# A change to a kernel

A Trainium2 kernel in raw Bass. Each change is traced through the code before it is run; then its result is given, and at the end why.

## The inputs

From the reference program:

~~~python
kernel_name = 'mk_decoder_preln_d2_seqx_r8_6d664f'
~~~

The reference program's inputs, by name, type and shape:

~~~text
x: float32 [2, 512, 128]
ctx_768: float32 [2, 77, 96]
L0_attn_cons_vec: float32 [16]
L0_attn_Wq: float32 [128, 128]
L0_attn_bq: float32 [128]
L0_attn_Wk: float32 [128, 128]
L0_attn_bk: float32 [128]
L0_attn_Wv: float32 [128, 128]
L0_attn_bv: float32 [128]
L0_attn_cg_W: float32 [128, 16]
L0_attn_cg_b: float32 [16]
L0_attn_am_W: float32 [16, 16]
L0_attn_am_b: float32 [16]
L0_attn_ca_Win: float32 [128, 384]
L0_attn_ca_bin: float32 [384]
L0_attn_ca_Wout: float32 [128, 128]
L0_attn_ca_bout: float32 [128]
L0_attn_mc_Win: float32 [128, 384]
L0_attn_mc_bin: float32 [384]
L0_attn_mc_Wout: float32 [128, 128]
L0_attn_mc_bout: float32 [128]
L0_attn_Wo: float32 [128, 128]
L0_attn_bo: float32 [128]
L0_xattn_Wq: float32 [128, 128]
L0_xattn_bq: float32 [128]
L0_xattn_Wk: float32 [96, 128]
L0_xattn_bk: float32 [128]
L0_xattn_Wv: float32 [96, 128]
L0_xattn_bv: float32 [128]
L0_xattn_Wo: float32 [128, 128]
L0_xattn_bo: float32 [128]
L0_ffn_centroids: float32 [8, 128]
L0_ffn_routing_bias: float32 [8]
L0_ffn_Wfc_r: float32 [8, 512, 128]
L0_ffn_Wproj_r: float32 [8, 128, 512]
L0_ffn_Wfc_sh: float32 [2, 512, 128]
L0_ffn_Wproj_sh: float32 [2, 128, 512]
L1_attn_qkv_w: float32 [384, 128]
L1_attn_qkv_b: float32 [384]
L1_attn_proj_w: float32 [128, 128]
L1_attn_proj_b: float32 [128]
L1_xattn_Wq: float32 [128, 128]
L1_xattn_bq: float32 [128]
L1_xattn_Wk: float32 [96, 128]
L1_xattn_bk: float32 [128]
L1_xattn_Wv: float32 [96, 128]
L1_xattn_bv: float32 [128]
L1_xattn_W1: float32 [128, 256]
L1_xattn_b1: float32 [256]
L1_xattn_W2: float32 [256, 128]
L1_xattn_b2: float32 [128]
L1_ffn_Wg: float32 [16, 128]
L1_ffn_W1: float32 [16, 128, 128]
L1_ffn_W2: float32 [16, 64, 128]
L1_ffn_Ws1: float32 [128, 256]
L1_ffn_Ws2: float32 [128, 128]
~~~

## The kernel

This version passes the check below. Parts that the changes do not touch are left out, as marked.

~~~python
from contextlib import ExitStack
import numpy as np
import concourse.bass as bass
from concourse import mybir
F32 = mybir.dt.float32
BF16 = mybir.dt.bfloat16
F32R = mybir.dt.float32r
ALU = mybir.AluOpType
ACT = mybir.ActivationFunctionType
AX = mybir.AxisListType
P = 128
D = 128
NB, S = 2, 512
NT = NB * S // P
TPB = S // P
# ... lines 16 to 43 left out
    def __init__(self, K, tag, banks=(0, 1)):
        self.K, self.tag, self.banks = K, tag, banks
# ... lines 46 to 54 left out
        K, nc = self.K, self.K.nc
        nc.scalar.activation(K.warm[:, :], K.eps[:, :], ACT.Sqrt)
    def stats(self, dve, b):
        K, nc = self.K, self.K.nc
# ... lines 59 to 64 left out
        K, nc = self.K, self.K.nc
# ... lines 66 to 73 left out
        K, nc = self.K, self.K.nc
# ... lines 75 to 81 left out
        K, nc = self.K, self.K.nc
# ... lines 83 to 87 left out
        K, nc = self.K, self.K.nc
# ... lines 89 to 95 left out
        K, nc = self.K, self.K.nc
# ... lines 97 to 110 left out
    def __init__(self, q, k, v, rows, heads, hd, b, key_tiles, q0, k0, out, scale, width, mparts, after=()):
# ... lines 112 to 114 left out
        self.after = after
# ... lines 116 to 176 left out
class Attention:
# ... lines 178 to 183 left out
    def __init__(self, K, tag, jobs, lead, lead_blocks, probs, osb, negmax, prologue=(), extras=None, held=(), evacuate_on_vector=False,
                 busy=(0, 0, 7)):
        self.evacuate_on_vector = evacuate_on_vector
        self.K, self.jobs, self.lead, self.lead_blocks = K, jobs, lead, lead_blocks
# ... lines 188 to 300 left out
        before = self.free_at[step][0]
# ... lines 302 to 313 left out
    def tensor(self, pe):
        K, nc, ps = self.K, self.K.nc, self.K.ps
        for step in self.order:
            kind, u, i = step
            if kind == "K":
                keep_busy(K, i, u)
# ... lines 320 to 384 left out
        nc, ps = self.K.nc, self.K.ps
# ... lines 386 to 436 left out
        nc, ps = self.K.nc, self.K.ps
# ... lines 438 to 485 left out
        self.K, self.items, self.slots, self.bank = K, items, slots, bank
# ... lines 487 to 527 left out
        K, nc, it = self.K, self.K.nc, self.items[n]
        bank = self.bank(n)
# ... lines 530 to 538 left out
        K, nc, it = self.K, self.K.nc, self.items[n]
# ... lines 540 to 566 left out
        K, nc, it = self.K, self.K.nc, self.items[n]
        bank = self.bank(n)
# ... lines 569 to 666 left out
def keep_busy(K, bank, count):
    for _ in range(count):
        K.nc.tensor.matmul(K.ps[:, bank, 3 * P:4 * P], K.squares[:, 0, :], K.squares[:, 1, :], start=True, stop=True,
                           skip_group_check=True)
def turn_tiles(nc, pe, K, src, bank0, ready, sem, first=0, count=NT):
# ... lines 672 to 689 left out
        K = Kernel()
        K.nc = nc
        K.sem = Sems(nc, ctx)
        def sb(name, shape, dt=F32, where=ctx):
            return where.enter_context(nc.sbuf_tensor(name, shape, dt))
        K.ps = ctx.enter_context(nc.psum_tensor("ps", [P, 8, 512], F32))
        K.x_tok = sb("x_tok", [P, NT, D])
        K.h_ft = sb("h_ft", [P, NB * S])
        K.xn = sb("xn", [P, NT, D])
        K.stats = sb("stats", [P, NT, 6])
        K.mv = sb("mv", [P, NT, 2])
        K.std = sb("std", [P, 2, NT])
        K.eps = sb("eps", [P, 1])
        K.warm = sb("warm", [P, 1])
        K.ident = sb("ident", [P, P])
        K.inv = sb("inv", [P, 64])
        K.by_strip = sb("columns_by_strip", [P, len(COLUMNS)])
        K.gate = sb("gate", [P, HALF])
# ... lines 708 to 716 left out
        K.squares = squares_sb
# ... lines 718 to 801 left out
        K, nc, ps, bank = self.K, self.K.nc, self.K.ps, self.bank_of.get(step)
# ... lines 803 to 848 left out
        K, nc = self.K, self.K.nc
# ... lines 850 to 1061 left out
            summed(nc.vector.tensor_tensor(gate_bias[:, :], gate_bias[:, :], col_at["L0_attn_cg_b"], ALU.add))
            dve.wait_ge(ln.turned, NT)
            nc.vector.tensor_copy(K.h_ft[:, HALF:2 * HALF], K.ps[:, ln.banks[1], :]).then_inc(ln.h_by_dve, 1)
            dve.wait_ge(made_v, 5)
            att.weight_chain = Chain(dve, K.sem("weights_quantised"))
            att.vector(dve)
def attention_block(nc, att):
    with nc.Block() as block:
        @block.sync
        def _(sp):
            att.sync(sp)
        @block.scalar
        def _(act):
            att.scalar(act)
        @block.tensor
        def _(pe):
            att.tensor(pe)
        @block.vector
        def _(dve):
            att.vector(dve)
def add_product(nc, dve, K, bank0, bias_row, done, added):
    for b in range(NB):
        tiles = K.x_tok[:, b * TPB:(b + 1) * TPB, :]
        nc.vector.tensor_tensor(tiles, tiles, bias_row.unsqueeze(1).broadcast_to([P, TPB, D]),
                                ALU.add).then_inc(added, 1)
    for b in range(NB):
        dve.wait_ge(added, NB + b)
        dve.wait_ge(done, TPB * (b + 1))
        tiles = K.x_tok[:, b * TPB:(b + 1) * TPB, :]
        nc.vector.tensor_tensor(tiles, tiles, K.ps[:, bank0 + b, :].rearrange("p (t d) -> p t d", d=D),
                                ALU.add).then_inc(added, 1)
def cross_attention_wide(K, sb, st, W, col, row, A, y_ft, tok_a, ft_a, late, ffn0_loaded, rest_loaded):
    nc = K.nc
    wfc, wproj, w1, w2, ws1, ws2, xw1, xw2 = late
    NK = CTX_LEN
    qx = sb("qx", [P, NB * S], F32, st)
    kx = sb("kx", [P, NB * NK], F32, st)
    vx = sb("vx", [NK, NB, D], F32, st)
    sx = sb("sx", [P, NT, NK], F32, st)
    px = sb("px", [NK, NB * S], F32, st)
    st8 = sb("st8", [P, 3, NT], F32, st)
    ln = LayerNorm(K, "ln1")
    n = {k: K.sem("x0_" + k) for k in ("kv_done", "k_out", "v_out", "q_done", "q_out", "s_done", "max_done",
                                       "shifted", "exp_done", "sum_done", "inverted", "normed", "turned", "p_out",
                                       "o_done", "o_out", "y_done", "added")}
    scale = 16.0 ** -0.5
    with nc.Block() as block:
        @block.sync
        def _(sp):
            sp.dma_start(wfc[:, :, :], A["L0_ffn_Wfc"]).then_inc(ffn0_loaded, 16)
            sp.dma_start(wproj[:, :, :], A["L0_ffn_Wproj"]).then_inc(ffn0_loaded, 16)
            sp.dma_start(w1[:, :, :], A["L1_ffn_W1"]).then_inc(rest_loaded, 16)
            sp.dma_start(w2[:, :, :], A["L1_ffn_W2"]).then_inc(rest_loaded, 16)
            sp.dma_start(ws1[:, :], A["L1_ffn_Ws1"]).then_inc(rest_loaded, 16)
            sp.dma_start(ws2[:, :], A["L1_ffn_Ws2"]).then_inc(rest_loaded, 16)
            sp.dma_start(xw1[:, :], A["L1_xattn_W1"]).then_inc(rest_loaded, 16)
            sp.dma_start(xw2[:, :, :], A["L1_xattn_W2"]).then_inc(rest_loaded, 16)
        @block.tensor
        def _(pe):
            nc.tensor.matmul(K.ps[:, 7, 0:NB * NK], W["L0_xattn_Wk"][:, :], y_ft[:, :], start=True,
                             stop=True).then_inc(n["kv_done"], 1)
            for b in range(NB):
# ... lines 1124 to 1134 stand in the diff
                    pe.wait_ge(n["q_out"], i // TPB + 1)
# ... lines 1136 to 1152 stand in the diff
                                 skip_group_check=True).then_inc(n["y_done"], 1)
        @block.scalar
        def _(act):
            act.wait_ge(n["kv_done"], 1)
            nc.scalar.activation(kx[:, :], K.ps[:, 7, 0:NB * NK], ACT.Identity,
                                 bias=col["L0_xattn_bk"]).then_inc(n["k_out"], 1)
            ln.scalar(act)
            for b in range(NB):
                act.wait_ge(n["q_done"], b + 1)
                nc.scalar.activation(qx[:, b * S:(b + 1) * S], K.ps[:, 2 + b, :], ACT.Identity,
                                     bias=col["L0_xattn_bq"]).then_inc(n["q_out"], 1)
            for b in range(NB):
                act.wait_ge(n["shifted"], b + 1)
                tiles = sx[:, b * TPB:(b + 1) * TPB, :]
                nc.scalar.activation(tiles, tiles, ACT.Exp, scale=scale).then_inc(n["exp_done"], 1)
            for b in range(NB):
                act.wait_ge(n["turned"], TPB * (b + 1))
                nc.scalar.copy(px[:, b * S:(b + 1) * S], K.ps[0:NK, b, :]).then_inc(n["p_out"], 1)
            for b in range(NB):
                act.wait_ge(n["o_done"], b + 1)
                nc.scalar.copy(ft_a[:, b * S:(b + 1) * S], K.ps[:, 2 + b, :]).then_inc(n["o_out"], 1)
        @block.vector
        def _(dve):
            ln.vector(dve)
            dve.wait_ge(n["kv_done"], 3)
            nc.vector.tensor_tensor(vx[:, :, :], K.ps[0:NK, 6, 0:NB * D].rearrange("p (b d) -> p b d", b=NB),
                                    row["L0_xattn_bv"][0:NK, :].unsqueeze(1).broadcast_to([NK, NB, D]),
                                    ALU.add).then_inc(n["v_out"], 1)
            for b in range(NB):
                t = slice(b * TPB, (b + 1) * TPB)
                scores = K.ps[:, 4 + b, 0:TPB * NK].rearrange("p (t k) -> p t k", k=NK)
                dve.wait_ge(n["s_done"], TPB * (b + 1))
                nc.vector.tensor_reduce(st8[:, 0, t], scores, AX.X, ALU.max).then_inc(n["max_done"], 1)
                dve.wait_ge(n["max_done"], b + 1)
                nc.vector.tensor_tensor(sx[:, t, :], scores, st8[:, 0, t].unsqueeze(2).broadcast_to([P, TPB, NK]),
                                        ALU.subtract).then_inc(n["shifted"], 1)
            for b in range(NB):
                t = slice(b * TPB, (b + 1) * TPB)
                dve.wait_ge(n["exp_done"], b + 1)
                nc.vector.tensor_reduce(st8[:, 1, t], sx[:, t, :], AX.X, ALU.add).then_inc(n["sum_done"], 1)
                dve.wait_ge(n["sum_done"], b + 1)
                nc.vector.reciprocal(st8[:, 2, t], st8[:, 1, t]).then_inc(n["inverted"], 1)
                dve.wait_ge(n["inverted"], b + 1)
                nc.vector.tensor_tensor(sx[:, t, :], sx[:, t, :],
                                        st8[:, 2, t].unsqueeze(2).broadcast_to([P, TPB, NK]),
                                        ALU.mult).then_inc(n["normed"], 1)
            add_product(nc, dve, K, 4, row["L0_xattn_bo"], n["y_done"], n["added"])
def top2(nc, dve, K, sb, st, tag, E, keys):
    chain = Chain(dve, K.sem(tag + "_top2"))
    down = sb(tag + "_down", [P, NT, E], F32, st)
    hit = sb(tag + "_hit", [P, NT, E], F32, st)
    best = sb(tag + "_best", [P, NT], F32, st)
    hot = [sb(f"{tag}_hot{i}", [P, NT, E], F32, st) for i in range(2)]
    for e in range(E):
        chain(nc.vector.memset(down[:, :, e:e + 1], float(E - e)))
    def run():
        wide = best[:, :].unsqueeze(2).broadcast_to([P, NT, E])
        for i in range(2):
            chain(nc.vector.tensor_reduce(best[:, :], keys, AX.X, ALU.max))
            chain(nc.vector.tensor_tensor(hit[:, :, :], keys, wide, ALU.is_equal))
            chain(nc.vector.tensor_tensor(hit[:, :, :], hit[:, :, :], down[:, :, :], ALU.mult))
            chain(nc.vector.tensor_reduce(best[:, :], hit[:, :, :], AX.X, ALU.max))
# ... lines 1215 to 1270 left out
        self.K, self.W, self.row, self.y_ft = K, W, row, y_ft
# ... lines 1272 to 1290 left out
        K, nc, keys = self.K, self.K.nc, NB * CTX_LEN
# ... lines 1292 to 1298 left out
        K, nc = self.K, self.K.nc
# ... lines 1300 to 1305 left out
        pool.wait_ge(self.n["first"], 1)
        self.K.nc.gpsimd.tensor_tensor(self.parts[:, LOW, :], self.full[:, :], as_f32(self.parts[:, HIGH, :]),
                                       ALU.subtract).then_inc(self.n["second"], 1)
    def values(self, dve, bank):
        K, nc = self.K, self.K.nc
        dve.wait_ge(self.n["made"], self.MADE)
        dve.wait_ge(self.n["first"], 1)
        bias = self.row["L1_xattn_bv"][0:CTX_LEN, :].rearrange("p (h d) -> p h d", d=8)
        for b in range(NB):
            product = K.ps[0:CTX_LEN, bank, 256 + b * D:256 + (b + 1) * D]
            nc.vector.tensor_tensor(self.v[0:CTX_LEN, b, 0, :, 0:8], product.rearrange("p (h d) -> p h d", d=8), bias,
                                    ALU.add).then_inc(self.n["v_out"], 1)
    def load(self, sp):
        n, loads = self.n, 0
        sp.wait_ge(n["made"], 5)
        for c, (_, part) in enumerate(PASSES):
            sp.wait_ge(n[("first", "second")[part]], 1)
            for j in range(4):
                for b in range(NB):
                    sp.dma_start(as_f32(self.k[32 * j + c:32 * j + 32:4, :, j, b * CTX_PAD:b * CTX_PAD + CTX_LEN]),
                                 as_f32(self.parts[32 * j:32 * j + 32, part, b * CTX_LEN:(b + 1) * CTX_LEN])) \
                        .then_inc(n["stacked"], 16)
                    loads += 1
        sp.wait_ge(n["stacked"], 16 * loads)
def experts_gelu(K, sb, st, W, routing_b, wfc, wproj, ffn0_loaded, nc, Q, X, weights, columns_sb):
    E, NS, FT = 8, 2, 4
    ln = LayerNorm(K, "ln2")
    SLOTS, LAG, WS = 6, 3, 3
    hid = sb("hid", [P, SLOTS, 512], F32, st)
    h2 = sb("h2", [P, 2, NB * S], F32R, st)
    wfc2 = sb("wfc2", [P, WS, 2, 512], F32R, st)
    comb = sb("comb", [P, NT, E], F32, st)
    raw = sb("raw", [P, NT, E], F32, st)
    rs = sb("rs", [P, NT, E], F32, st)
    keys = sb("keys", [P, NT, E], F32, st)
    tmp = sb("tmp", [P, NT, E], F32, st)
    g2 = sb("g2", [P, 6, NT], F32, st)
    n = {k: K.sem("f0_" + k) for k in ("raw_done", "biased", "sig1", "sig2", "gathered", "e_done", "comb_ready",
                                       "h_high", "h_low", "w_high", "w_low", "fc_done", "gelu_done", "hid_used",
                                       "residual", "y_read", "constants", "bias_turned", "bias_out", "wT_turned",
                                       "wT_out", "ends")}
    next_ln = LayerNorm(K, "ln3", banks=(6, 7))
    bias0 = COLUMNS.index("L1_attn_bq")
    order = list(range(E, E + NS)) + list(range(E))
    work = [(e, b) for e in order[:-2] for b in range(NB)] + [(e, b) for b in range(NB) for e in order[-2:]]
    final = {b: max(g for g, w in enumerate(work) if w[1] == b) for b in range(NB)}
    before = {g: max([p for p in range(g) if work[p][1] == b], default=None) for g, (_, b) in enumerate(work)}
    M = FT * len(work)
    PER = FT * NB
    ROUTING_AT = 2 * FT
    BIAS_AT = 4 * FT
    CROSS_AT = 6 * FT
    def y_bank(g):
        return g % 2
    def cut_high(act, k):
        if k >= WS:
            act.wait_ge(n["fc_done"], PER * (k - WS + 1))
        nc.scalar.copy(wfc2[:, k % WS, HIGH, :], wfc[:, order[k], :]).then_inc(n["w_high"], 1)
    def cut_low(eng, ops, k):
        eng.wait_ge(n["w_high"], k + 1)
        ops.tensor_tensor(wfc2[:, k % WS, LOW, :], wfc[:, order[k], :], as_f32(wfc2[:, k % WS, HIGH, :]),
                          ALU.subtract).then_inc(n["w_low"], 1)
# ... lines 1368 to 1379 stand in the diff
                if m < NB * FT and m % FT == 0:
                    pe.wait_ge(n["h_low"], b + 1)
                if m >= 4:
                    pe.wait_ge(n["gelu_done"], m - 3)
                if m % FT == 0:
                    pe.wait_ge(n["w_low"], k + 1)
                f = (m % FT) * P
                three_passes(nc, K.ps[:, 2 + m % 4, :], lambda a: wfc2[:, k % WS, a, f:f + P],
                             lambda a: h2[:, a, b * S:(b + 1) * S], True, True).then_inc(n["fc_done"], 1)
            def proj(m):
                g, f = m // FT, m % FT
                e = work[g][0]
                pe.wait_ge(n["gelu_done"], m + 1)
                if f == 0 and g >= 2:
                    pe.wait_ge(n["y_read"], g - 1)
                for i in range(TPB):
                    last = nc.tensor.matmul(K.ps[:, y_bank(g), i * P:(i + 1) * P], hid[:, m % SLOTS, i * P:(i + 1) * P],
                                            wproj[:, FT * e + f, :], start=(f == 0 and i == 0), stop=(f == FT - 1),
                                            skip_group_check=True)
                last.then_inc(n["hid_used"], 1)
            for m in range(M + LAG):
                if m < M:
                    fc(m)
                if m == BIAS_AT:
                    for a in range(3):
                        nc.tensor.transpose(K.ps[0:1, 6, a * P:(a + 1) * P], columns_sb[:, bias0 + a:bias0 + a + 1],
                                            K.ident[:, :]).then_inc(n["bias_turned"], 1)
                if m == BIAS_AT + 4:
                    pe.wait_ge(n["bias_out"], 3)
                    for a in range(WeightQuant.COUNT):
                        nc.tensor.transpose(K.ps[:, 6, a * P:(a + 1) * P], weights.out[:, a, :], K.ident[:, :]) \
                            .then_inc(n["wT_turned"], 1)
                if m == CROSS_AT:
                    pe.wait_ge(n["comb_ready"], 1)
                    X.project(pe, 7)
                if m == M:
                    pe.wait_ge(n["wT_out"], 3)
                    next_ln.turn(pe, 0)
                if m >= LAG:
                    proj(m - LAG)
            pe.wait_ge(X.n["first"], 1)
            pe.wait_ge(X.n["v_out"], NB)
            pe.wait_ge(n["gelu_done"], M)
            pe.wait_ge(n["constants"], 11)
            Q.bias_first(K)
            next_ln.turn(pe, 1)
        @block.scalar
        def _(act):
            def strip_order(tile, source):
                return (tile.rearrange("p (j g d) -> p j g d", j=4, g=4),
                        source.rearrange("p (d g j) -> p j g d", g=4, j=4))
            act.wait_ge(ffn0_loaded, 32)
            cut_high(act, 0)
            ln.scalar(act)
            ln.wait(act)
            for b in range(NB):
                nc.scalar.copy(h2[:, HIGH, b * S:(b + 1) * S], K.h_ft[:, b * S:(b + 1) * S]).then_inc(n["h_high"], 1)
            cut_high(act, 1)
            act.wait_ge(n["biased"], 1)
            nc.scalar.activation(rs[:, :, :], raw[:, :, :], ACT.Sigmoid).then_inc(n["sig1"], 1)
            nc.scalar.activation(keys[:, :, :], tmp[:, :, :], ACT.Sigmoid).then_inc(n["sig2"], 1)
            for m in range(M):
# ... lines 1442 to 1600 left out
        self.K = K
# ... lines 1602 to 1614 left out
        self.K, self.bank, self.n, self.tops, self.ones = K, bank, 2 * w, tops, ones
# ... lines 1616 to 1620 left out
        K, nc, n = self.K, self.K.nc, self.n
        pe.wait_ge(self.reduced, 1)
        nc.tensor.transpose(K.ps[0:n, self.bank, 0:P], ends, K.ident[:, :]).then_inc(self.turned, 1)
        pe.wait_ge(self.diagonal, 1)
        nc.tensor.matmul(K.ps[:, self.bank, P:P + n], self.ones[0:n, :], self.tops[0:n, 1:1 + n], start=True,
                         stop=True, skip_group_check=True).then_inc(self.spread, 1)
    def vector(self, dve, chain):
        K, nc, n = self.K, self.K.nc, self.n
        dve.wait_ge(self.turned, 1)
        chain(nc.vector.tensor_reduce(self.tops[0:n, 0:1], K.ps[0:n, self.bank, 0:P], AX.X, ALU.max))
        nc.vector.tensor_scalar(self.tops[0:n, 1:1 + n], K.ident[0:n, 0:n], self.tops[0:n, 0:1], None, ALU.mult) \
            .then_inc(self.diagonal, 1)
        dve.wait_ge(self.spread, 1)
        return K.ps[:, self.bank, P:P + n]
def quantised_attention(K, sb, st, row, Q, tok_a, ft_a, nc):
    T = NB * S
    q = sb("q_strips", [P, 4, T], BF16, st)
    k = sb("k_strips", [P, 4, T], BF16, st)
    t = sb("qkv_scaled", [P, 3, T], F32, st)
    ints = sb("ints", [P, 2, T], BF16, st)
    x_scaled = sb("x_scaled", [P, T], F32, st)
    xq = sb("xq", [P, T], F32R, st)
    w_high = sb("wq_high", [P, 2, D], F32R, st)
    w_low = sb("wq_low", [P, 2, D], F32R, st)
    w_v = sb("wq_v", [P, D], F32, st)
    o_ints = sb("o_ints", [P, NT, D], BF16, st)
    x_range = Ranges(nc, sb("x_range", [P, 6, 1], F32, st), 1)
    qkv_range = Ranges(nc, sb("qkv_range", [P, 6, 3], F32, st), 3)
    out_range = Ranges(nc, sb("out_range", [P, 6, 1], F32, st), 1)
    tops = sb("tops", [6, 7], F32, st)
    score_scale = sb("score_scale", [P, 1], F32, st)
    mparts = sb("mparts_q", [4, 3, 2, 512], BF16, st)
    n = {x: K.sem("q1_" + x) for x in ("x_scale", "x_quant", "w_high", "w_low", "w_v", "q_done", "k_done", "v_done",
                                       "reduced", "ranges", "q_scaled", "k_scaled", "v_scaled", "k_first", "q_ints0", "k_ints0", "q_ints1", "k_ints1",
                                       "v_ints", "v_ready", "first_strip", "strips", "score_scale", "o_scaled",
                                       "o_ints", "o_turned", "o_out0", "o_out1", "bias_added", "y_done", "added")}
    spread_qkv = Spread(K, "q1_qkv", 0, 3, tops, Q.ones)
    spread_out = Spread(K, "q1_out", 0, 1, tops, Q.ones)
    BANK = Q.BANK
    def half(b):
        return slice(b * S, (b + 1) * S)
    jobs = []
    for b in range(NB):
        for g in range(4):
            for first, count in [(0, 2), (2, 2)] if g == b == 0 else [(0, 4)]:
                jobs.append(StripJob(q, k, Q.v, g, b, tok_a, score_scale, mparts, first, count))
    jobs[0].after = [(n["first_strip"], 2), (n["q_scaled"], 2), (n["v_scaled"], 2)]
    for u in range(2, len(jobs)):
        jobs[u].after = [(n["strips"], 2 * (u - 1))]
    jobs[0].after_b = [(n["k_first"], 1), (n["k_scaled"], 1), (n["v_scaled"], 2)]
    for b in range(NB):
        jobs[5 * b].after_v = [(n["v_ready"], b + 1)]
    att = QuantAttention(K, "attq", jobs, 2, 8, *attention_buffers(sb, "q", st), evacuate_on_vector=True,
                         busy=(12, 2, 1))
    def strip_of(ops, which, g, b):
        return ops.tensor_scalar((q, k)[which][:, g, half(b)], ints[:, which, half(b)], Q.low(which, g),
                                 Q.high(which, g), ALU.max, ALU.min)
    with nc.Block() as block:
        @block.tensor
        def _(pe):
            for b in range(NB):
# ... lines 1682 to 1687 stand in the diff
                    pe.wait_ge(n["x_quant"], b + 1)
                    nc.tensor.matmul(K.ps[:, BANK[a] + b, :], w_high[:, a, :], xq[:, half(b)], start=False, stop=False,
                                     skip_group_check=True)
                    pe.wait_ge(n["w_low"], 1)
                    nc.tensor.matmul(K.ps[:, BANK[a] + b, :], w_low[:, a, :], xq[:, half(b)], start=False, stop=True,
                                     skip_group_check=True).then_inc((n["q_done"], n["k_done"])[a], 1)
            pe.wait_ge(n["w_v"], 1)
            for b in range(NB):
                for i in range(TPB):
                    tokens = slice(b * S + i * P, b * S + (i + 1) * P)
                    last = nc.tensor.matmul(K.ps[:, BANK[2] + b, i * P:(i + 1) * P], as_f32(xq[:, tokens]), w_v[:, :],
                                            start=False, stop=True, skip_group_check=True)
                last.then_inc(n["v_done"], 1)
# ... lines 1701 to 1706 stand in the diff
                                 Q.ident[:, :], start=True, stop=True, skip_group_check=True) \
# ... lines 1708 to 1713 stand in the diff
        @block.scalar
        def _(act):
            act.wait_ge(n["x_scale"], 1)
            scale = x_range.column(Ranges.SCALE)
            nc.scalar.activation(w_high[:, :, :], Q.wT[:, 0:2, :], ACT.Identity, scale=scale).then_inc(n["w_high"], 1)
            nc.scalar.activation(w_v[:, :], Q.wT[:, 2, :], ACT.Identity, scale=scale).then_inc(n["w_v"], 1)
            act.wait_ge(n["ranges"], 1)
            for a, b in ((0, 0), (0, 1), (1, 1), (2, 0), (2, 1)):
                nc.scalar.activation(t[:, a, half(b)], K.ps[:, BANK[a] + b, :], ACT.Identity, bias=Q.round[:, :],
                                     scale=qkv_range.column(Ranges.INV, a)) \
                    .then_inc((n["q_scaled"], n["k_scaled"], n["v_scaled"])[a], 1)
            nc.scalar.activation(K.warm[:, :], K.eps[:, :], ACT.Exp)
            act.wait_ge(n["score_scale"], 1)
            att.scalar(act)
            act.wait_ge(n["o_turned"], TPB)
            nc.scalar.copy(ft_a[:, half(0)], K.ps[:, 4, :]).then_inc(n["o_out0"], 1)
        @block.vector
        def _(dve):
            chain = Chain(dve, K.sem("q1_chain"))
            ends = x_range.tile[:, 0:2, 0]
            chain(nc.vector.scalar_tensor_tensor(out=ends, in0=Q.ends[:, :, 0], scalar=0.0, in1=Q.ends[:, :, 1],
                                                 op0=ALU.max, op1=ALU.max))
            chain(x_range.follow_ints(chain))
            nc.vector.engine_nop().then_inc(n["x_scale"], 1)
            chain(x_range.scaled(nc.vector, x_scaled[:, half(0)], K.h_ft[:, half(0)]))
            x_range.ints(nc.vector, xq[:, half(0)], x_scaled[:, half(0)]).then_inc(n["x_quant"], 1)
            dve.wait_ge(n["w_high"], 1)
            nc.vector.scalar_tensor_tensor(out=w_low[:, :, :], in0=Q.wT[:, 0:2, :], scalar=x_range.column(Ranges.SCALE),
                                           in1=as_f32(w_high[:, :, :]), op0=ALU.mult, op1=ALU.subtract) \
                .then_inc(n["w_low"], 1)
            chain(x_range.scaled(nc.vector, x_scaled[:, half(1)], K.h_ft[:, half(1)]))
            x_range.ints(nc.vector, xq[:, half(1)], x_scaled[:, half(1)]).then_inc(n["x_quant"], 1)
            for a in range(3):
                dve.wait_ge((n["q_done"], n["k_done"], n["v_done"])[a], 2)
                last = qkv_range.reduce(chain, K.ps[:, BANK[a]:BANK[a] + 2, :].rearrange("p b t -> p (b t)"), a)
                if a < 2:
                    chain(last)
            last.then_inc(spread_qkv.reduced, 1)
            ends = spread_qkv.vector(dve, chain).rearrange("p (e a) -> p e a", e=2)
            chain(nc.vector.tensor_scalar(qkv_range.tile[:, 0:2, :], ends, 0.0, None, ALU.max))
            qkv_range.follow_ints(chain).then_inc(n["ranges"], 1)
            dve.wait_ge(n["ranges"], 1)
            qkv_range.scaled(nc.vector, t[:, 1, half(0)], K.ps[:, BANK[1], :], 1).then_inc(n["k_first"], 1)
            dve.wait_ge(n["k_first"], 1)
            qkv_range.ints(nc.vector, ints[:, 1, half(0)], t[:, 1, half(0)], 1).then_inc(n["k_ints0"], 1)
            dve.wait_ge(n["q_scaled"], 1)
            qkv_range.ints(nc.vector, ints[:, 0, half(0)], t[:, 0, half(0)], 0).then_inc(n["q_ints0"], 1)
            dve.wait_ge(n["k_ints0"], 1)
            strip_of(nc.vector, 1, 0, 0).then_inc(n["first_strip"], 1)
            dve.wait_ge(n["q_ints0"], 1)
            strip_of(nc.vector, 0, 0, 0).then_inc(n["first_strip"], 1)
            nc.vector.tensor_scalar(score_scale[:, :], qkv_range.column(Ranges.SCALE, 0),
                                    qkv_range.column(Ranges.SCALE, 1), 8.0 ** -0.5, ALU.mult, ALU.mult) \
                .then_inc(n["score_scale"], 1)
            att.vector(dve)
            dve.wait_ge(*att.free_at["T", len(jobs) - 1, 0][1])
            flat = tok_a[:, :, :].rearrange("p t d -> p (t d)")
            out_range.reduce(chain, flat).then_inc(spread_out.reduced, 1)
            for b in range(NB):
                tiles = K.x_tok[:, b * TPB:(b + 1) * TPB, :]
                nc.vector.tensor_tensor(tiles, tiles, row["L1_attn_proj_b"].unsqueeze(1).broadcast_to([P, TPB, D]),
# ... lines 1775 to 1793 left out
                                               op1=ALU.add).then_inc(n["added"], 1)
        @block.gpsimd
        def _(pool):
            def values(b):
                pool.wait_ge(n["v_scaled"], b + 1)
                tile = t[:, 2, half(b)]
                qkv_range.ints(nc.gpsimd, tile, tile, 2).then_inc(n["v_ints"], 1)
                pool.wait_ge(n["v_ints"], b + 1)
                nc.gpsimd.tensor_scalar(Q.v[:, b, :, :, 0:8], tile.rearrange("p (t h d) -> p t h d", t=TPB, d=8),
                                        qkv_range.column(Ranges.SCALE, 2), None, ALU.mult).then_inc(n["v_ready"], 1)
            def strips(g, b):
                for which in range(2):
                    strip_of(nc.gpsimd, which, g, b).then_inc(n["strips"], 1)
            pool.wait_ge(n["first_strip"], 2)
            strips(1, 0)
            values(0)
            strips(2, 0)
            strips(3, 0)
            for a, scaled, done in ((0, (n["q_scaled"], 2), n["q_ints1"]), (1, (n["k_scaled"], 1), n["k_ints1"])):
                pool.wait_ge(*scaled)
                qkv_range.ints(nc.gpsimd, ints[:, a, half(1)], t[:, a, half(1)], a).then_inc(done, 1)
            pool.wait_ge(n["q_ints1"], 1)
            pool.wait_ge(n["k_ints1"], 1)
            strips(0, 1)
            values(1)
            for g in range(1, 4):
                strips(g, 1)
        @block.sync
        def _(sp):
            att.sync(sp)
def cross_attention_heads(K, sb, st, W, col, row, X, tok_a, ft_a, xw1, xw2, rest_loaded, nc):
    NK = CTX_LEN
    ln = LayerNorm(K, "ln4")
    relu = sb("relu_x", [P, 2, NB * S], F32, st)
    q_high = sb("q_high_x", [P, NB * S], F32R, st)
    q_low = sb("q_low_x", [P, NB * S], F32R, st)
    mparts = sb("mparts_x", [4, 5, 2, 512], F32R, st)
    s = {k: [K.sem(f"x1_{k}{b}") for b in range(NB)] for k in ("projected", "high", "low", "stacked")}
    bias = X.bias("L1_xattn_bq")
    jobs = [CrossJob(X.q, X.k, X.v, 32, list(range(g, g + 4)), 8, b, [(0, NK)], b * S, b * CTX_PAD, tok_a, 8.0 ** -0.5,
                     32, mparts) for b in range(NB) for g in (0, 4, 8, 12)]
    for b in range(NB):
        jobs[4 * b].after = [(s["stacked"][b], 48)]
    att = Attention(K, "attx", jobs, 4, 6, *attention_buffers(sb, "x", st), busy=(6, 2, 7))
    def half(b):
        return slice(b * S, (b + 1) * S)
    def low_part(dve, b):
        dve.wait_ge(s["high"][b], 1)
        nc.vector.scalar_tensor_tensor(out=q_low[:, half(b)], in0=K.ps[:, 4 + b, :], scalar=bias,
                                       in1=as_f32(q_high[:, half(b)]), op0=ALU.add, op1=ALU.subtract) \
            .then_inc(s["low"][b], 1)
    def load(eng, b, which):
        for c in which:
            part = PASSES[c][0]
            eng.wait_ge(s[("high", "low")[part]][b], 1)
            eng.dma_start(as_f32(X.q[c::4, :, half(b)]), as_f32((q_high, q_low)[part][:, half(b)])) \
                .then_inc(s["stacked"][b], 16)
    with nc.Block() as block:
        @block.sync
        def _(sp):
            load(sp, 0, (0, 2))
            load(sp, 1, (0, 1, 2))
# ... lines 1856 to 1861 stand in the diff
                interleaved(nc, K.ps[:, 4 + b, :], W["L1_xattn_Wq"], K.h_ft[:, half(b)], STRIP_SIDES) \
                    .then_inc(s["projected"][b], 1)
            att.tensor(pe)
        @block.scalar
        def _(act):
            ln.scalar(act)
            for b in range(NB):
                act.wait_ge(s["projected"][b], 1)
                nc.scalar.activation(q_high[:, half(b)], K.ps[:, 4 + b, :], ACT.Identity, bias=bias) \
                    .then_inc(s["high"][b], 1)
                if b == 0:
                    load(act, 0, (1,))
            nc.scalar.activation(K.warm[:, :], K.eps[:, :], ACT.Exp)
            att.scalar(act)
        @block.vector
        def _(dve):
            ln.vector(dve)
            for b in range(NB):
                low_part(dve, b)
            att.vector(dve)
    n = {k: K.sem("x1_" + k) for k in ("o_turned", "o_out", "h_done", "h_out", "y_done", "added")}
    with nc.Block() as block:
# ... lines 1884 to 1889 stand in the diff
                for f in range(2):
                    nc.tensor.matmul(K.ps[:, 2 + 2 * b + f, :], xw1[:, f * P:(f + 1) * P],
                                     ft_a[:, b * S:(b + 1) * S], start=True, stop=True).then_inc(n["h_done"], 1)
            for i in range(NT):
                if i % TPB == 0:
                    pe.wait_ge(n["h_out"], 2 * (i // TPB + 1))
                for f in range(2):
                    last = nc.tensor.matmul(K.ps[:, 6 + i // TPB, P * (i % TPB):P * (i % TPB) + P],
                                            relu[:, f, i * P:(i + 1) * P], xw2[:, f, :], start=(f == 0),
                                            stop=(f == 1), skip_group_check=True)
                last.then_inc(n["y_done"], 1)
        @block.scalar
        def _(act):
            for b in range(NB):
                act.wait_ge(n["o_turned"], TPB * (b + 1))
                nc.scalar.copy(ft_a[:, b * S:(b + 1) * S], K.ps[:, b, :]).then_inc(n["o_out"], 1)
            for b in range(NB):
                for f in range(2):
                    act.wait_ge(n["h_done"], 2 * b + f + 1)
                    nc.scalar.activation(relu[:, f, b * S:(b + 1) * S], K.ps[:, 2 + 2 * b + f, :], ACT.Relu,
                                         bias=col[("L1_xattn_b1a", "L1_xattn_b1b")[f]]).then_inc(n["h_out"], 1)
        @block.vector
        def _(dve):
            add_product(nc, dve, K, 6, row["L1_xattn_b2"], n["y_done"], n["added"])
def experts_silu(K, sb, st, W, w1, w2, ws1, ws2, out, rest_loaded, nc, Q):
    E, NP_ = 16, 8
    ln = LayerNorm(K, "ln5")
    SLOTS, LAG, CUTS, PARTS = 6, 3, 3, 72
    SHARED = NB
    sg = sb("sg", [P, 3, 512], F32, st)
    hid = sb("hid1", [P, SLOTS, 512], F32, st)
    h2 = sb("h1_parts", [P, 2, NB * S], F32R, st)
    up2 = sb("up_parts", [P, CUTS, 2, 256], F32R, st)
    comb = sb("comb1", [P, NT, E], F32, st)
    rest = sb("comb1_rest", [P, NT, E], F32, st)
    parts = sb("comb1_parts", [P, NT, PARTS], BF16, st)
    comb_t = sb("comb1_t", [PARTS, NB * S], BF16, st)
    pick = sb("pick1", [PARTS, NP_, 2, 64], BF16, st)
    prob = sb("prob1", [P, NT, E], F32, st)
    tmp = sb("tmp1", [P, NT, E], F32, st)
    red = sb("red1", [P, 3, NT], F32, st)
    n = {k: K.sem("f1_" + k) for k in ("raw_done", "shifted", "exp_done", "comb_ready", "comb_turned", "comb_out",
                                       "made", "padded", "h_high", "h_low", "w_high", "w_low", "ug_done", "silu_done",
                                       "prod_done", "spread", "weighted", "hid_used", "added", "stored")}
    work = [(k, b) for k in range(NP_ + 1) for b in range(NB)]
    M = len(work)
    def bank(m):
        return 2 + 2 * (m % 2)
    def spread_bank(m):
        return 6 + m % 2
    def raw_up(k):
        return ws1[:, :] if k == 0 else w1[:, 2 * (k - 1):2 * k, :].rearrange("p f d -> p (f d)")
    def raw_down(k):
        return ws2[:, :] if k == 0 else w2[:, k - 1, :]
    def cut_high(act, k):
        if k >= CUTS:
            act.wait_ge(n["ug_done"], NB * (k - CUTS + 1))
        nc.scalar.copy(up2[:, k % CUTS, HIGH, :], raw_up(k)).then_inc(n["w_high"], 1)
    def cut_low(dve, k):
        dve.wait_ge(n["w_high"], k + 1)
        nc.vector.tensor_tensor(up2[:, k % CUTS, LOW, :], raw_up(k), as_f32(up2[:, k % CUTS, HIGH, :]),
                                ALU.subtract).then_inc(n["w_low"], 1)
# ... lines 1952 to 1959 stand in the diff
                                     W["L1_ffn_Wg"][:, :], start=True, stop=True,
                                     skip_group_check=True).then_inc(n["raw_done"], 1)
            def up(m):
                k, b = work[m]
                if m < NB:
                    pe.wait_ge(n["h_low"], b + 1)
                if m >= 2:
                    pe.wait_ge(n["prod_done"], m - 1)
                pe.wait_ge(n["w_low"], k + 1)
                for f in range(2):
                    last = three_passes(nc, K.ps[:, bank(m) + f, :],
                                        lambda a: up2[:, k % CUTS, a, f * P:(f + 1) * P],
                                        lambda a: h2[:, a, b * S:(b + 1) * S], True, True)
                last.then_inc(n["ug_done"], 1)
            def spread(m):
                k, b = work[m]
                if m >= SHARED + 2:
                    pe.wait_ge(n["weighted"], m - 2 - SHARED + 1)
                nc.tensor.matmul(K.ps[:, spread_bank(m), :], pick[:, k - 1, :, :].rearrange("p a d -> p (a d)"),
                                 comb_t[:, b * S:(b + 1) * S], start=True, stop=True).then_inc(n["spread"], 1)
            def down(m):
                k, b = work[m]
                if m < SHARED:
                    pe.wait_ge(n["prod_done"], m + 1)
                else:
                    pe.wait_ge(n["weighted"], m - SHARED + 1)
                for i in range(TPB):
                    last = nc.tensor.matmul(K.ps[:, b, i * P:(i + 1) * P], hid[:, m % SLOTS, i * P:(i + 1) * P],
                                            raw_down(k), start=(k == 0 and i == 0), stop=(k == NP_),
                                            skip_group_check=True)
                last.then_inc(n["hid_used"], 1)
            AHEAD = SHARED + 2
            for m in range(M + LAG):
                if m == SHARED:
                    raw()
# ... lines 1995 to 2000 stand in the diff
                        nc.tensor.matmul(K.ps[0:PARTS, 6 + i // TPB, P * (i % TPB):P * (i % TPB) + P],
                                         parts[:, i, :], Q.ident[:, :], start=True, stop=True,
                                         skip_group_check=True).then_inc(n["comb_turned"], 1)
                    pe.wait_ge(n["comb_out"], 2)
                if AHEAD <= m < M:
                    up(m)
                if m == AHEAD - 1:
                    spread(SHARED)
                if AHEAD <= m <= M:
                    spread(m - 1)
                if m >= LAG:
                    down(m - LAG)
        @block.scalar
        def _(act):
            act.wait_ge(rest_loaded, 16 * 6)
            cut_high(act, 0)
            cut_high(act, 1)
            cut_high(act, 2)
            ln.scalar(act)
            ln.wait(act)
            for b in range(NB):
                nc.scalar.copy(h2[:, HIGH, b * S:(b + 1) * S], K.h_ft[:, b * S:(b + 1) * S]).then_inc(n["h_high"], 1)
            for m in range(M):
                if m == SHARED:
                    act.wait_ge(n["shifted"], 1)
                    nc.scalar.activation(prob[:, :, :], prob[:, :, :], ACT.Exp).then_inc(n["exp_done"], 1)
                act.wait_ge(n["ug_done"], m + 1)
                if m >= 3:
                    act.wait_ge(n["prod_done"], m - 2)
                nc.scalar.activation(sg[:, m % 3, :], K.ps[:, bank(m) + 1, :], ACT.Silu).then_inc(n["silu_done"], 1)
                if m == SHARED + 1:
                    for b in range(NB):
                        act.wait_ge(n["comb_turned"], TPB * (b + 1))
                        nc.scalar.copy(comb_t[:, b * S:(b + 1) * S], K.ps[0:PARTS, 6 + b, :]).then_inc(n["comb_out"], 1)
                if m % NB == 1 and m // NB + CUTS <= NP_:
                    cut_high(act, m // NB + CUTS)
        @block.gpsimd
        def _(pool):
            made = Chain(pool, n["made"])
            made(nc.gpsimd.memset(pick[:, :, :, :].rearrange("p k a d -> p (k a d)"), 0.0))
            for part in range(3):
                made(nc.gpsimd.affine_select(out=pick[:, :, :, :], in_=pick[:, :, :, :], compare_op=ALU.not_equal,
                                             fill=1.0, base=-E * part, pattern=[[-2, NP_], [-1, 2], [0, 64]],
                                             channel_multiplier=1))
            nc.gpsimd.memset(parts[:, :, 3 * E:PARTS], 0.0).then_inc(n["padded"], 1)
            for b in range(NB):
                pool.wait_ge(n["h_high"], b + 1)
                ln.wait(pool)
                half = slice(b * S, (b + 1) * S)
                nc.gpsimd.tensor_tensor(h2[:, LOW, half], K.h_ft[:, half], as_f32(h2[:, HIGH, half]),
                                        ALU.subtract).then_inc(n["h_low"], 1)
        @block.sync
        def _(sp):
            for b in range(NB):
                sp.wait_ge(n["added"], b + 1)
                sp.dma_start(out[b].rearrange("(t p) d -> p t d", p=P), K.x_tok[:, b * TPB:(b + 1) * TPB, :]) \
                    .then_inc(n["stored"], 16)
            sp.wait_ge(n["stored"], 32)
        @block.vector
        def _(dve):
            run, chain = top2(nc, dve, K, sb, st, "f1", E, tmp[:, :, :])
# ... lines 2062 to 2189 left out
~~~

## The check

Each version is built for the chip and then run in the instruction-level simulator with its race detector on. The run must end, and the outputs must be finite and agree with the reference within bounds. A version can fail by a data race, a semaphore race, a deadlock, NaN or inf, wrong values, a read of memory that it has not written, or a refusal by the build. The simulator fills memory that was never written with NaN and refuses most reads of bytes that still belong to an earlier tile.

## Change 1, to the kernel above

~~~diff
--- before.py
+++ after.py
@@ -1124,11 +1124,13 @@
                 nc.tensor.matmul(K.ps[0:NK, 6, b * D:(b + 1) * D], y_ft[:, b * NK:(b + 1) * NK],
                                  W["L0_xattn_Wv"][:, :], start=True, stop=True,
                                  skip_group_check=True).then_inc(n["kv_done"], 1)
+            keep_busy(K, 5, 6)
             ln.tensor(pe)
             ln.wait(pe)
             for b in range(NB):
                 nc.tensor.matmul(K.ps[:, 2 + b, :], W["L0_xattn_Wq"][:, :], K.h_ft[:, b * S:(b + 1) * S],
                                  start=True, stop=True).then_inc(n["q_done"], 1)
+            keep_busy(K, 5, 2)
             pe.wait_ge(n["k_out"], 1)
             for i in range(NT):
                 if i % TPB == 0:
@@ -1136,17 +1138,22 @@
                 nc.tensor.matmul(K.ps[:, 4 + i // TPB, (i % TPB) * NK:(i % TPB + 1) * NK], qx[:, i * P:(i + 1) * P],
                                  kx[:, (i // TPB) * NK:(i // TPB + 1) * NK], start=True, stop=True,
                                  skip_group_check=True).then_inc(n["s_done"], 1)
+            keep_busy(K, 1, 10)
             for i in range(NT):
+                if i == TPB:
+                    keep_busy(K, 1, 1)
                 pe.wait_ge(n["normed"], i // TPB + 1)
                 nc.tensor.transpose(K.ps[0:NK, i // TPB, P * (i % TPB):P * (i % TPB) + P], sx[:, i, :],
                                     K.ident[:, :]).then_inc(n["turned"], 1)
             pe.wait_ge(n["v_out"], 1)
             for b in range(NB):
+                keep_busy(K, 3, 1)
                 pe.wait_ge(n["p_out"], b + 1)
                 nc.tensor.matmul(K.ps[:, 2 + b, :], vx[:, b, :], px[:, b * S:(b + 1) * S], start=True,
                                  stop=True).then_inc(n["o_done"], 1)
             for i in range(NT):
                 if i % TPB == 0:
+                    keep_busy(K, 5, 1)
                     pe.wait_ge(n["o_out"], i // TPB + 1)
                 nc.tensor.matmul(K.ps[:, 4 + i // TPB, P * (i % TPB):P * (i % TPB) + P],
                                  ft_a[:, i * P:(i + 1) * P], W["L0_xattn_Wo"][:, :], start=True, stop=True,
@@ -1368,12 +1375,14 @@
     with nc.Block() as block:
         @block.tensor
         def _(pe):
+            keep_busy(K, 6, 8)
             ln.tensor(pe)
             ln.wait(pe)
             for i in range(NT):
                 nc.tensor.matmul(K.ps[:, 7, i * E:(i + 1) * E], K.h_ft[:, i * P:(i + 1) * P],
                                  W["L0_ffn_centroids"][:, :], start=True, stop=True,
                                  skip_group_check=True).then_inc(n["raw_done"], 1)
+            keep_busy(K, 6, 3)
             def fc(m):
                 e, b = work[m // FT]
                 k = order.index(e)
@@ -1682,6 +1691,7 @@
                 nc.tensor.matmul(K.ps[:, BANK[2] + b, :], Q.ones_row[0:1, 0:P],
                                  Q.bias[0:1, 2, :].unsqueeze(1).broadcast_to([1, TPB, D]), start=True, stop=False,
                                  skip_group_check=True)
+            keep_busy(K, 1, 6)
             pe.wait_ge(n["w_high"], 1)
             for a in range(2):
                 for b in range(NB):
@@ -1701,6 +1711,7 @@
             spread_qkv.tensor(pe, qkv_range.tile[:, 0:2, :].rearrange("p e a -> p (e a)"))
             att.tensor(pe)
             spread_out.tensor(pe, out_range.tile[:, 0:2, :].rearrange("p e a -> p (e a)"))
+            keep_busy(K, 6, 6)
             for i in range(NT):
                 pe.wait_ge(n["o_ints"], i // TPB + 1)
                 nc.tensor.matmul(K.ps[:, 4 + i // TPB, P * (i % TPB):P * (i % TPB) + P], o_ints[:, i, :],
@@ -1708,6 +1719,7 @@
                     .then_inc(n["o_turned"], 1)
             for i in range(NT):
                 if i % TPB == 0:
+                    keep_busy(K, 6, 1 - i // TPB)
                     pe.wait_ge((n["o_out0"], n["o_out1"])[i // TPB], 1)
                 nc.tensor.matmul(K.ps[:, 2 + i // TPB, P * (i % TPB):P * (i % TPB) + P], ft_a[:, i * P:(i + 1) * P],
                                  Q.wT[:, 3, :], start=True, stop=True, skip_group_check=True).then_inc(n["y_done"], 1)
@@ -1856,6 +1868,7 @@
             att.sync(sp)
         @block.tensor
         def _(pe):
+            keep_busy(K, 6, 6)
             ln.tensor(pe)
             for b in range(NB):
                 ln.wait_half(pe, b)
@@ -1884,6 +1897,7 @@
         @block.tensor
         def _(pe):
             turn_tiles(nc, pe, K, tok_a, 0, None, n["o_turned"])
+            keep_busy(K, 7, 1)
             pe.wait_ge(rest_loaded, 16 * 6)
             for b in range(NB):
                 pe.wait_ge(n["o_out"], b + 1)
@@ -1952,8 +1966,10 @@
     with nc.Block() as block:
         @block.tensor
         def _(pe):
+            keep_busy(K, 6, 12)
             ln.tensor(pe)
             ln.wait(pe)
+            keep_busy(K, 6, 5)
             def raw():
                 for i in range(NT):
                     nc.tensor.matmul(K.ps[:, 7, i * E:(i + 1) * E], K.h_ft[:, i * P:(i + 1) * P],
@@ -1995,6 +2011,7 @@
                 if m < AHEAD:
                     up(m)
                 if m == AHEAD - 1:
+                    keep_busy(K, 6, 10)
                     pe.wait_ge(n["made"], 4)
                     pe.wait_ge(n["comb_ready"], 1)
                     for i in range(NT):
~~~

### Trace

1. The hunks in order. Every added line but `if i == TPB:` calls `keep_busy`, which issues `count` matmuls with `start=True, stop=True` into `K.ps[:, bank, 384:512]`, reading `K.squares[:, 0, :]` and `K.squares[:, 1, :]`, with no semaphore.
 - `cross_attention_wide`: bank 5 x6 before `ln.tensor`; bank 5 x2 after the q matmuls; bank 1 x10 after the scores; bank 1 x1 at `i == TPB`; bank 3 x1 for each b; bank 5 x1 at i = 0 and 4.
 - `experts_gelu`: bank 6 x8 at the start, x3 after the centroid matmuls.
 - `quantised_attention`: bank 1 x6 after the `BANK[2]` bias matmuls; bank 6 x6 after `spread_out.tensor`; bank 6 x(1 - i // TPB) at i = 0 and 4.
 - `cross_attention_heads`: bank 6 x6 at the start; bank 7 x1 after `turn_tiles` in the second block.
 - `experts_silu`: bank 6 x12 at the start, x5 after `ln.wait(pe)`, x10 at `m == AHEAD - 1`.

2. Operand legality and waits. The output is [128, 128] fp32, 512 bytes inside one 2 KiB bank, with SBUF operands. TensorE may do that. No semaphore is incremented or awaited, so no wait count changes and no cycle can appear. Three hazards remain: a bank being accessed by another engine, live data in columns 384:512, and an open accumulation group whose bits `start=True` clears. The Trainium skill's PSUM page says such a clear covers the whole 2 KiB bank in the written quadrants, here all four.

3. `K.squares`. Are its bytes written before the first new read? `K.squares = squares_sb` is printed, but `squares_sb` is set up in lines left out, as is its load. The wide block's first PE instruction already uses `W["L0_xattn_Wk"]` without a wait, so that weight is resident by then, and likely the others. No printed line writes `squares` later. The fill itself cannot be read off; no printed line contradicts it.

4. Do consecutive blocks order against each other? Several new matmuls are the first PE instruction of a block. The sharpest case is `experts_silu`: `keep_busy(K, 6, 12)` follows a block whose DVE ends in `add_product(nc, dve, K, 6, ...)`, reading banks 6 and 7. Without a barrier that would be a collision, because no wait precedes the matmul. In `cross_attention_heads` the second block opens with `turn_tiles(nc, pe, K, tok_a, 0, None, n["o_turned"])`, with `None` as its `ready`. It reads `tok_a`, the attention output of the block before, and no wait is printed between them. This only holds if leaving a block makes the engines finish. On that evidence the cross-block accesses are ordered.

5. Wide block, bank 5 x6 and x2. In this block bank 5 is first otherwise written by scores for i = 4..7 (`4 + i // TPB`). DVE reads it after `s_done >= 8`. Both `keep_busy` calls are earlier on PE, and the PSUM page says matmuls complete in program order. Scores use `start=True`, so no stale 384:512 column is added in. DVE reads only `0:TPB * NK`, every column of which is rewritten.

6. Wide block, bank 1 x10. Bank 1 held the second half of the turned LayerNorm (`banks=(0, 1)`). Is its evacuation finished? The `ln.wait(pe)` precedes q matmuls that read all of `h_ft`, including half 1, which comes from that bank, so the evacuation must precede them. Then transposes i = 0..3 go to bank 0 and ACT copies bank 0 after `turned >= 4`. At i = 4 the extra matmul hits bank 1, which ACT reads only after `turned >= 8`. Transposes 4..7 rewrite columns 0..511 on partitions 0:NK afterwards. No live data lies there.

7. Wide block, bank 3. ACT reads bank 3 for q with b = 1 and then increments `q_out` to 2. PE has `pe.wait_ge(n["q_out"], i // TPB + 1)`, which at i = 4 asks for 2, long before the loop. At b = 0 the filler goes to bank 3 and the product to bank 2. At b = 1 the filler goes to bank 3 while ACT may copy bank 2, a different bank. Then the b = 1 product overwrites all of bank 3 with `start=True`, and only then is `o_done` 2. The ordering is explicit.

8. Wide block, bank 5 x1 at i = 0 and 4. DVE's last read of score bank 5 is the subtract giving `shifted` 2. ACT waits on it before `exp_done` 2, and DVE waits on that before `normed` 2, which PE awaited at transpose i = 4. At i = 0 the bank is free. At i = 4 bank 4 holds finished y tiles that DVE may be reading after `y_done >= 4`, but the filler goes to bank 5, whose y tiles come after it. DVE reads bank 5 only at `done >= 8`. Does the filler spoil a y tile? No: i = 7 writes columns 384:512 later.

9. `experts_gelu`, bank 6. LayerNorm uses 0 and 1, raw scores use 7, `fc` uses 2..5, `proj` uses 0 and 1. Bank 6 is first otherwise written at m = `BIAS_AT` = 16, by transposes into columns 0:384 of one partition. Both fillers (8 and 3) precede m = 0. The later `weights.out` transposes and `next_ln` rewrite what they need. No accumulation is open in bank 6.

10. `quantised_attention`, bank 1 x6. This is the dangerous placement: it sits after bias matmuls with `start=True, stop=False` and before products with `start=False`. Is bank 1 one of `BANK[a] + b`? The constant is in a left-out line, but the uses bound it. `Q.bias_first(K)` runs after `gelu_done >= M`, which frees banks 2..5, and before `next_ln.turn(pe, 1)`, which uses bank 7. `spread_qkv` writes bank 0 while ACT and DVE still have to read q, k and v from `BANK[a] + b` after `ranges`, so bank 0 is not one of the six. Three pairs of adjacent banks, disjoint and without bank 0, could include 1 only as (1, 2), (3, 4), (5, 6) or with 7 left over. But `bias_first` must avoid bank 6, which `next_ln.turn(pe, 0)` just filled, and bank 7, to be filled next. That leaves 2..5 for q and k, and 6, 7 for v in the new block, matching v's bias being issued here separately. Bank 1 is then free, and expert output in it was consumed in the previous block. No open group loses its bits.

11. Bank 6 after `spread_out.tensor`. That call waits `reduced`, which DVE raises after `att.vector(dve)`, the wait on the last "T" step and the reduction of `tok_a`. So attention reads of PSUM are over, ACT's included, since the final output depends on them. DVE then reads bank 0 columns 128 on, not bank 6. o_ints use banks 4, 5 and y uses 2, 3. At i = 0 the count is 1; at i = 4 it is 0, so the `range` is empty.

12. `cross_attention_heads`. Bank 6 x6 comes before the LayerNorm (0, 1) and the projections (4, 5); the attention starts later on the same PE queue. In the second block bank 7 gets its y tiles only for i >= 4, after `h_out` 4, each with `start=(f == 0)`. The filler is before all of them, with ACT reading only banks 0 and 1 then.

13. `experts_silu`. Bank 6 x12 relies on step 4. The x5 follows `ln.wait(pe)`; `up` uses 2..5, `down` 0 and 1, `raw` 7. At m = `AHEAD - 1` = 3, x10 goes to bank 6 before the comb turns into banks 6, 7 and before `spread(2)`, the first spread into 6. The accumulating `down` groups live in banks 0 and 1, so no bits of theirs are cleared.

14. Weighing. Every filler goes to a bank with no live data, no open group and no other reader at that point. The riskiest access is `keep_busy(K, 1, 6)` between the open bias groups, closed by the spread using bank 0 and `bias_first` preceding the bank 7 turn; next is silu's opening filler, closed by the block boundary on which `turn_tiles(..., None, ...)` depends. The residual doubt is the unseen `squares` load. The forecast is that the version passes.

Verdict before the run: it passes the check (chance of passing: 93 in 100).

### Result

The version passed the check.

## Why change 1 passed

A near version failed with a data race:

~~~text
PsumBankConflict: PSUM bank conflict (core 0): PE WRITE(ps) and the earlier DVE READ(ps) both use PSUM bank 6, partitions 0-31, and nothing orders them: the earlier instruction is DVE instruction #295 and engine PE is only synchronized with DVE instructions through #294.
Prior Instruction I-3132 : DVE TensorTensor wait:S[x0_kv_done]>=3 out=[dt.float32@vx_set:[[256, 77], [1, 256]]] in=[dt.float32@ps_set+3072:[[4096, 77], [1, 256]], dt.float32@bias_rows_set+512:[[1152, 77], [0, 2], [1, 128]]] op=AluOpType.add  update:S[x0_v_out]++1
[cut]
~~~

From that version to this one:

~~~diff
--- before.py
+++ after.py
@@ -1125,5 +1125,5 @@
                                  W["L0_xattn_Wv"][:, :], start=True, stop=True,
                                  skip_group_check=True).then_inc(n["kv_done"], 1)
-            keep_busy(K, 6, 6)
+            keep_busy(K, 5, 6)
             ln.tensor(pe)
             ln.wait(pe)
@@ -1131,5 +1131,5 @@
                 nc.tensor.matmul(K.ps[:, 2 + b, :], W["L0_xattn_Wq"][:, :], K.h_ft[:, b * S:(b + 1) * S],
                                  start=True, stop=True).then_inc(n["q_done"], 1)
-            keep_busy(K, 6, 2)
+            keep_busy(K, 5, 2)
             pe.wait_ge(n["k_out"], 1)
             for i in range(NT):
@@ -1139,8 +1139,8 @@
                                  kx[:, (i // TPB) * NK:(i // TPB + 1) * NK], start=True, stop=True,
                                  skip_group_check=True).then_inc(n["s_done"], 1)
-            keep_busy(K, 6, 10)
+            keep_busy(K, 1, 10)
             for i in range(NT):
                 if i == TPB:
-                    keep_busy(K, 6, 1)
+                    keep_busy(K, 1, 1)
                 pe.wait_ge(n["normed"], i // TPB + 1)
                 nc.tensor.transpose(K.ps[0:NK, i // TPB, P * (i % TPB):P * (i % TPB) + P], sx[:, i, :],
@@ -1148,5 +1148,5 @@
             pe.wait_ge(n["v_out"], 1)
             for b in range(NB):
-                keep_busy(K, 6, 1)
+                keep_busy(K, 3, 1)
                 pe.wait_ge(n["p_out"], b + 1)
                 nc.tensor.matmul(K.ps[:, 2 + b, :], vx[:, b, :], px[:, b * S:(b + 1) * S], start=True,
@@ -1154,5 +1154,5 @@
             for i in range(NT):
                 if i % TPB == 0:
-                    keep_busy(K, 6, 1)
+                    keep_busy(K, 5, 1)
                     pe.wait_ge(n["o_out"], i // TPB + 1)
                 nc.tensor.matmul(K.ps[:, 4 + i // TPB, P * (i % TPB):P * (i % TPB) + P],
~~~

The near version broke at the bank choice in `cross_attention_wide`. The near version's message gives the rule: PE and DVE may not both use one bank and partition range unordered. The Trainium skill's PSUM page agrees, per bank and quadrant, even for disjoint columns. There DVE `#295` reads bank 6, columns 0:256, for `vx` and raises `v_out`, while the fillers wrote columns 384:512 of that bank. PE reaches `pe.wait_ge(n["v_out"], 1)` only after the transposes. The message does not name the filler. PE being synchronized through `#294` points, likely, to `keep_busy(K, 6, 2)` or `keep_busy(K, 6, 10)`, both after `ln.wait(pe)` and before any `normed` wait.

The passing version uses banks that PE's own waits have freed, except that the bank 5 fillers before the scores rest on the block boundary, the first of them preceding every PE wait printed in the block. Bank 5 gets its scores later on the PE queue, and DVE reads them only at `s_done` 8. Bank 1 was emptied before `ln.wait(pe)` let PE read all of `h_ft`. Bank 3 was read by ACT before `q_out` 2, which PE awaits at i = 4. Bank 5's fillers at i = 0 and 4 of the last loop follow `normed` 2, which comes after the last score read. Every live column is rewritten afterwards.

On a chip. No chip run of this version is shown, and a pass in the simulator leaves that open.

The trace in hindsight. The forecast was right. Steps 5 to 8 decided it: they close each bank that replaced bank 6 in the wide block, though no step mentions that bank 6 was the unsafe choice there.

Step 10 is false at "could include 1 only as (1, 2), (3, 4), (5, 6) or with 7 left over". Three adjacent pairs from banks 1 to 7 that include bank 1 can also be (1, 2), (3, 4), (6, 7) or (1, 2), (4, 5), (6, 7). Its exclusion of bank 1 is therefore not proved, and `BANK` and `bias_first` are left out.

Step 14 calls that filler the riskiest access; the near run shows the wide block's choice was at least as exposed. The result settles the doubts over `squares` and the block boundary for the simulator only.

To carry over. When filler matmuls are added to a PE queue, check for each bank which other engine last reads it and whether PE has already waited on that read. Disjoint columns of the same bank do not help.
